# A change to a kernel

A Trainium2 kernel in raw Bass for eight cores. Each change is traced through the code before it is run; then its result is given, and at the end why.

## The inputs

From the reference program:

~~~python
kernel_name = 'mk_macaron_d2_jaxref_r8_62f761'
~~~

The reference program's inputs, by name, type and shape, before any split over the cores:

~~~text
L0_attn_x: float32 [4, 512, 128]
L0_attn_qkv_w: float32 [3072, 128]
L0_attn_out_w: float32 [128, 1024]
L0_attn_bias_p: float32 [16, 1, 1]
L0_attn_bias_a: float32 [16, 1, 1]
L0_attn_rope_freqs: float32 [32]
L0_ffn_gate_w: float32 [32, 128]
L0_ffn_gate_b: float32 [32]
L0_ffn_w1: float32 [32, 129, 512]
L0_ffn_w2: float32 [32, 513, 128]
L1_attn_Wq: float32 [128, 128]
L1_attn_Wk: float32 [128, 128]
L1_attn_Wv: float32 [128, 128]
L1_attn_Wo: float32 [128, 128]
L1_ffn_w_gate: float32 [352, 128]
L1_ffn_w_up: float32 [352, 128]
L1_ffn_w_down: float32 [128, 352]
~~~

## The kernel

This version passes the check below. Parts that the changes do not touch are left out, as marked.

~~~python
import math
from contextlib import ExitStack
import numpy as np
import concourse.bass as bass
from concourse import mybir
F32 = mybir.dt.float32
I32 = mybir.dt.int32
F32R = mybir.dt.float32r
ALU = mybir.AluOpType
ACT = mybir.ActivationFunctionType
AX = mybir.AxisListType
NCORES = 8
P = 128
B, S, D = 4, 512, 128
TB = S // P
TO = TB // 2
# ... lines 17 to 20 left out
NJ = 4
NR = E // NJ
NC1 = H1 // P
# ... lines 24 to 29 left out
NU = 8
# ... lines 31 to 37 left out
        self.e, self.sem, self.n = e, sem, 0
# ... lines 39 to 42 left out
def build(nc, a, out):
    ctx = ExitStack()
    with ctx:
        def sb(name, shape, dt=F32):
            return ctx.enter_context(nc.sbuf_tensor(name, shape, dt))
        def sem(name):
            return ctx.enter_context(nc.semaphore(name))
# ... lines 50 to 52 left out
        xo = sb("xo", [P, TO, D])
        xTo = sb("xTo", [P, SO])
        cst = sb("cst", [P, 80])
        gwT, mine, acol, pcol = cst[:, 0:E], cst[:, 32:34], cst[:, 34:50], cst[:, 50:66]
# ... lines 57 to 67 left out
        mTm = sb("mTm", [P, NJ, NR * NR])
        hTm = sb("hTm", [P, NC1, NJ, NR * NR])
        o_sb = sb("o_sb", [P, D])
        gat = sb("gat", [P, 4, S])
        prob, rest, hsb, expl = gat[:, 0, :], gat[:, 1, :], gat[:, 1, :], gat[:, 2, :]
# ... lines 73 to 85 left out
        st = sb("st", [P, TB, 6])
# ... lines 87 to 94 left out
        rsum = sb("rsum", [P, 2, NU])
        nmax = sb("nmax", [P, 4])
        sums = sb("sums", [P, 4])
        PS = ctx.enter_context(nc.psum_tensor("PS", [P, 8, 512], F32))
# ... lines 99 to 104 left out
        W2 = own(phase2, "W2", [P, E * NC1 * D])
        w2_sb = W2[:, :].rearrange("p (e c d) -> p e c d", e=E, c=NC1)
# ... lines 107 to 122 left out
        LOW = (low_bits[:, 0, :], low_bits[:, 1, :])
        COSP = (qcos[:, :], kcs[:, 0, :])
        SINP = (gat[:, 3, :], kcs[:, 1, :])
        HIGH = (scr[:, 5, :], gat[:, 1, :])
# ... lines 127 to 132 left out
        RB1 = own(phase2, "RB1", [P, TO, P])
        K4 = own(phase2, "K4", [P, 4, S], F32R)
        Q4 = own(phase2, "Q4", [P, 4, SO])
        wo1 = own(phase2, "wo1", [P, 4, D])
        wqk1 = own(phase2, "wqk1", [P, 2, 4, P])
        wv1 = own(phase2, "wv1", [P, D])
        phase2.close()
        phase1.close()
        QP1 = own(phase1, "QP1", [P, 4, 4, SO], F32R)
        SS1 = own(phase1, "SS1", [P, 3, S])
        VS1 = own(phase1, "VS1", [P, 4, 4, 4, 32])
        q_xs, q_m, q_e = (own(phase1, n, [P, 2, 2 * I4]) for n in ("q_xs", "q_m", "q_e"))
        q_sc, q_ri = (own(phase1, n, [P, 2, 2 * I4 // BLK]) for n in ("q_sc", "q_ri"))
        f_sg, f_h = (own(phase1, n, [P, 2, 2, I4]) for n in ("f_sg", "f_h"))
        f_hq = own(phase1, "f_hq", [P, 2, 2, I4P])
# ... lines 148 to 153 stand in the diff
        s_ldb, s_ldq = sem("expert_biases_loaded"), sem("wqkv_loaded")
        s_ldo = sem("wo0_loaded")
        s_w1 = [sem(f"w1_experts{g}_loaded") for g in range(NR)]
        s_w2 = [sem(f"w2_experts{g}_loaded") for g in range(NR)]
        s_ld1 = sem("attn1_weights_loaded")
        s_idt, s_io, s_hmk, s_zer, s_sl1 = (sem("ident_ready"), sem("iotas_ready"), sem("head_mask_ready"), sem("masks_zeroed"),
                                            sem("sel1_ready"))
        s_d1, s_dm = sem("key_minus_query_ready"), sem("causal_tables_ready")
        s_gwz, s_gw = sem("gate_pads_zeroed"), sem("gate_ready")
        s_st, s_ln, s_std, s_xn = sem("stats_ready"), sem("variance_ready"), sem("std_ready"), sem("xn_ready")
        s_tp, s_xT = sem("xT_in_psum"), sem("xT_ready")
        s_lg, s_nm, s_ex, s_C = sem("logits_ready"), sem("logit_max_ready"), sem("logit_exp_ready"), sem("C_ready")
        s_rct, s_rcc = sem("reciprocal_rows_in_psum"), sem("reciprocal_rows_ready")
        s_lgx, s_rc, s_CT2 = sem("logits_for_exp_ready"), sem("logit_sum_reciprocals_ready"), sem("CT_second_half_ready")
        s_ctp, s_CT, s_mps, s_mT = sem("CT_in_psum"), sem("CT_ready"), sem("merged_in_psum"), sem("merged_ready")
        s_h, s_hg, s_htp, s_hT = sem("hidden_in_psum"), sem("hidden_ready"), sem("hiddenT_in_psum"), sem("hiddenT_ready")
        s_ops, s_o, s_y0 = sem("expert_out_in_psum"), sem("expert_out_ready"), sem("moe_y_in_psum")
# ... lines 171 to 174 left out
        s_q1, s_qx, s_qh = sem("h0_scaled"), sem("quantised_x_ready"), [sem(f"quantised_h{p}_ready") for p in range(2)]
        s_h1x, s_h1a = sem("h1_part_scaled"), sem("h1_part_magnitude_ready")
        s_ga, s_up, s_sg, s_hm, s_tph, s_hqT, s_dn = (sem("gate_in_psum"), sem("up_in_psum"), sem("silu_ready"), sem("h_ready"), sem("hqT_in_psum"),
                                                sem("hqT_ready"), sem("down_in_psum"))
        s_eps, s_wo1z, s_xTo = sem("eps_ready"), sem("wo1_zeroed"), sem("own_xT_ready")
        s_fin, s_out = sem("out_tiles_ready"), sem("out_stored")
        block = ctx.enter_context(nc.Block())
        def end_stage(e):
            e.drain().then_inc(s_bar, 1)
        def wait_stage(e, k):
            at(e, s_bar, 5 * k)
        def barrier(e, k):
            end_stage(e)
            wait_stage(e, k)
        XN_BEFORE = (0, 4, 8, 12, 16, 20)
# ... lines 190 to 199 stand in the diff
            last.then_inc(s_ln, 1)
            e.wait_ge(s_std, l + 1)
            ch(e.reciprocal(rstd[:, 0:tiles], std[:, 0:tiles]))
        def ln_apply(e, src, tiles):
            for t in tiles:
                e.tensor_scalar(xn[:, t, :], src[:, t, :], mv[:, t, 0:1], rstd[:, t:t + 1], ALU.subtract, ALU.mult).then_inc(s_xn, 1)
        def ln_table(e, l):
            e.activation(warm[:, l:l + 1], eps[:, 0:1], ACT.Sqrt)
        def ln_act(e, l, tiles):
            e.wait_ge(s_ln, l + 1)
            e.activation(std[:, 0:tiles], mv[:, 0:tiles, 1], ACT.Sqrt, bias=eps[:, 0:1]).then_inc(s_std, 1)
            e.activation(warm[:, 6 + l:7 + l], eps[:, 0:1], ACT.Silu if l in (3, 5) else ACT.Exp)
            wait_stage(e, l)
        def keep_warm(e, bank, count):
            for _ in range(count):
                e.matmul(PS[:, bank, 0:P], ident[:, :], ident[:, :], start=True, stop=True)
        def xt_pe(e, l, k):
            for t in range(TB):
                e.wait_ge(s_xn, XN_BEFORE[l] + t + 1)
                last = e.transpose(PS[:, t // 2, t % 2 * P:(t % 2 + 1) * P], xn[:, t, :], ident[:, :])
                if t % 2:
                    last.then_inc(s_tp, 1)
        def xt_act(e, k):
            for i in range(2):
                e.wait_ge(s_tp, 2 * k + i + 1)
# ... lines 225 to 230 stand in the diff
            def hidden(half, g):
                e.wait_ge(s_w1[g], 16 * (r + 1))
                for j in range(NJ):
                    last = e.matmul(PS[32 * j:32 * j + NR, H_BANK[half], 0:HALF], mTm[:, j, NR * g:NR * g + NR],
                                    w1_sb[:, NJ * g + j, HALF * half:HALF * (half + 1)], start=False, stop=(g == NR - 1),
                                    skip_group_check=True)
                if g == NR - 1:
                    last.then_inc(s_h, 1)
            def hidden_t(half):
                e.wait_ge(s_hg, 2 * r + half + 1)
                for i in range(2):
                    c = 2 * half + i
# ... lines 243 to 249 stand in the diff
                                        w2_sb[:, NJ * g + j, c, :], start=False, stop=(final and c == chunks[-1]),
                                        skip_group_check=True)
                if final:
                    last.then_inc(s_ops, 1)
            if r == 0:
                e.wait_ge(s_ldc, 16)
                e.wait_ge(s_eps, 2)
            for bank in (LOGITS, LOGITS_EXP):
                e.matmul(PS[:, bank, :], ident[:, :], gb.broadcast_to([P, S]), start=True, stop=False, skip_group_check=True)
            if r == 1:
                keep_warm(e, 2, WARM_LN)
            xt_pe(e, 2 * r, k)
            if r == 0:
                e.wait_ge(s_gw, 1)
            else:
                keep_warm(e, 2, WARM_COPY)
            for bank, done in ((LOGITS, s_lg), (LOGITS_EXP, s_lgx)):
                for i in range(2):
                    e.wait_ge(s_xT, 2 * k + i + 1)
                    last = e.matmul(PS[:, bank, 2 * P * i:2 * P * (i + 1)], gwTp[:, :], xT[:, 2 * P * i:2 * P * (i + 1)],
                                    start=False, stop=(i == 1), skip_group_check=True)
                last.then_inc(done, 1)
# ... lines 272 to 274 left out
            for half in range(2):
                e.matmul(PS[:, H_BANK[half], 0:HALF], sel1[:, :], b1p[:, HALF * half:HALF * (half + 1)], start=True, stop=False,
                         skip_group_check=True)
            e.matmul(PS[:, 3, 0:D], sel1[:, :], b2p, start=True, stop=False, skip_group_check=True)
            if r == 1:
                keep_warm(e, 2, WARM_TOP8)
            e.wait_ge(s_C, r + 1)
            for t in range(TB):
                last = e.transpose(PS[:, CT_BANK[t // 2], t % 2 * P:(t % 2 + 1) * P], prob[:, t * P:(t + 1) * P], ident[:, :])
                if t % 2:
                    last.then_inc(s_ctp, 1)
            e.wait_ge(s_rc, r + 1)
            e.transpose(PS[:, LOGITS, 0:P], rc_rows, ident[:, :]).then_inc(s_rct, 1)
            keep_warm(e, 7, WARM_COPY - 1)
            for t in range(TB):
                e.wait_ge((s_CT, s_CT2)[t // 2], r + 1)
                last = e.matmul(PS[:, 6, 0:P], xn[:, t, :], CT[:, t, :], start=(t == 0), stop=(t == TB - 1))
            last.then_inc(s_mps, 1)
            e.wait_ge(s_mT, r + 1)
            if r == 0:
                for g in range(NR):
                    for half in range(2):
                        hidden(half, g)
                for half in range(2):
                    hidden_t(half)
                e.wait_ge(s_hT, 2)
# ... lines 301 to 307 stand in the diff
                for g in range(NR):
                    if g == NR // 2:
                        hidden_t(0)
                    hidden(1, g)
                e.wait_ge(s_hT, 3)
                for g in range(NR):
                    if g == NR // 2:
                        hidden_t(1)
                    expert_out(range(0, 2), g, False)
                e.wait_ge(s_hT, 4)
                for g in range(NR):
# ... lines 319 to 327 stand in the diff
            ln_act(e, 2 * r, TB)
            xt_act(e, k)
            e.wait_ge(s_nm, r + 1)
            e.wait_ge(s_lgx, r + 1)
            e.activation(expl, PS[:, LOGITS_EXP, :], ACT.Exp, bias=col[:, 0:1], accum_out=col[:, 1:2]).then_inc(s_ex, 1)
            e.wait_ge(s_ctp, 2 * r + 1)
            e.activation(gat[:, 2, 0:2 * P], PS[:, CT_BANK[0], 0:2 * P], ACT.Copy).then_inc(s_CT, 1)
            e.wait_ge(s_rct, r + 1)
            e.activation(rc_cols, PS[:, LOGITS, 0:P], ACT.Copy).then_inc(s_rcc, 1)
            if r == 0:
                prep_act(e)
            for half in range(2):
                e.wait_ge(s_h, 2 * r + half + 1)
                e.activation(hsb[:, HALF * half:HALF * (half + 1)], PS[:, H_BANK[half], 0:HALF], ACT.Gelu).then_inc(s_hg, 1)
            if r == 0:
# ... lines 343 to 347 left out
            e.activation(o_sb[:, :], PS[:, 3, 0:D], ACT.Copy, scale=col[:, 2:3]).then_inc(s_o, 1)
# ... lines 349 to 355 left out
        def moe_dve(e, ch, r):
            ln_dve(e, ch, 2 * r, x, TB)
            wait_stage(e, 2 * r)
            if r == 0:
                e.wait_ge(s_ldc, 16)
                e.wait_ge(s_gwz, 1)
                e.tensor_copy(gwTp[:, :].rearrange("p (j b) -> p j b", j=NJ)[:, :, 0:NR],
                              gwT.rearrange("p (r j) -> p j r", j=NJ)).then_inc(s_gw, 1)
# ... lines 364 to 372 left out
            e.scalar_tensor_tensor(prob, rest, BIG, expl, ALU.is_ge, ALU.mult).then_inc(s_C, 1)
            ch(e.reciprocal(col[:, 2:3], col[:, 1:2]))
            e.tensor_scalar(rc_rows, ident[:, :], 0.0, col[:, 2:3], ALU.mult, ALU.add).then_inc(s_rc, 1)
# ... lines 376 to 383 left out
            merged, rc = (v.rearrange("p (j b) -> p j b", j=NJ)[:, :, 0:NR] for v in (PS[:, 6, 0:P], rc_cols))
            e.tensor_tensor(mTm[:, :, 0::NR + 1], merged, rc, ALU.mult).then_inc(s_mT, 1)
            def hidden_copy(half):
                e.wait_ge(s_htp, 2 * r + half + 1)
                for i in range(2):
                    last = e.tensor_copy(hTm[:, 2 * half + i, :, 0::NR + 1],
                                         PS[:, HT_BANK[half], i * P:(i + 1) * P].rearrange("p (j b) -> p j b", j=NJ)[:, :, 0:NR])
                last.then_inc(s_hT, 1)
            if r == 0:
                prep_tables(e, ch)
                hidden_copy(0)
                hidden_copy(1)
                for h in range(16):
                    table(e, h)
            else:
                e.wait_ge(s_wq, 1)
                e.wait_ge(s_ldg[1], 16)
                weight_scale(e, ch, *gate_up(1))
                weight_round(e, ch, *gate_up(1))
                hidden_copy(0)
                e.wait_ge(s_wq, 2)
                e.wait_ge(s_ldg[0], 16)
# ... lines 406 to 414 stand in the diff
            ch(e.tensor_scalar(sc, sc, 1.0 / 6.0, 1e-12, ALU.mult, ALU.max))
            ch(e.reciprocal(ri, sc))
        def quant_magic(e, ch, src, ri, xs, ex, m):
            ch(e.scalar_tensor_tensor(xs, src, 1.0 - 2.0 ** -22, ri, ALU.mult, ALU.mult))
            ch(e.tensor_scalar(ex, xs.bitcast(I32), 0x7F800000, None, ALU.bitwise_and))
            return e.tensor_scalar(m, ex.bitcast(F32), 1.0, MAGIC, ALU.max, ALU.mult)
        def bc(sc, nb):
            return sc.unsqueeze(2).broadcast_to([sc.shape[0], nb, BLK])
        def blocks(v):
            return v.rearrange("p (n k) -> p n k", k=BLK)
        def weight_operands(rows, nb):
            n = nb * BLK
            return q8_sc[0:rows, 0:nb], q8_ri[0:rows, 0:nb], q8_xs[0:rows, 0:n], q8_e[0:rows, 0:n], q8_m[0:rows, 0:n]
        def weight_scale(e, ch, w, rows, nb):
            sc, ri, xs, ex, m = weight_operands(rows, nb)
            quant_scale(e, ch, blocks(w), sc, ri)
            ch(quant_magic(e, ch, blocks(w), bc(ri, nb), blocks(xs), blocks(ex.bitcast(I32)), blocks(m)))
        def weight_round(e, ch, w, rows, nb):
            sc, ri, xs, ex, m = weight_operands(rows, nb)
            ch(e.tensor_tensor(xs, xs, m, ALU.add))
# ... lines 435 to 447 left out
        def q_operands(r, kind, p):
            nt = UT[r]
            if kind == "x":
                src = dst = blocks(xn[:, nt * p:nt * p + nt, :].rearrange("p t d -> p (t d)"))
                n = nt * D
            else:
                src = blocks(f_h[:, p, 0:nt, :].rearrange("p t i -> p (t i)"))
                dst = f_hq[:, p, 0:nt, 0:I4].rearrange("p t (n k) -> p t n k", k=BLK)
                n = nt * I4
            return src, dst, [v[:, p, 0:n] for v in (q_xs, q_e, q_m)], [v[:, p, 0:n // BLK] for v in (q_sc, q_ri)]
        def quant_round(e, ch, r, kind, p):
            src, dst, (xs, ex, mm), (sc, ri) = q_operands(r, kind, p)
            nb = sc.shape[-1]
            ch(e.tensor_tensor(xs, xs, mm, ALU.add))
# ... lines 462 to 485 left out
        def fp4_pe(e, r):
            nt = UT[r]
            def gate_up(p):
# ... lines 489 to 494 left out
                if p == 0:
                    keep_warm(e, 6, WARM_COPY - 1)
# ... lines 497 to 504 left out
            def down(p):
# ... lines 506 to 513 left out
                keep_warm(e, 1 - p, 2)
                for k in range(nt):
                    e.wait_ge(s_hqT, h_tile(r, p, k) + 1)
                    for c in range(3):
                        last = e.matmul(PS[:, 1 - p, k * D:(k + 1) * D], f_hT[:, p, k, c, :], wd[:, c, :],
                                        start=(c == 0), stop=(c == 2), skip_group_check=True)
                last.then_inc(s_dn, 1)
            keep_warm(e, 6, WARM_QUANT[r])
            for p in range(2):
                gate_up(p)
            keep_warm(e, 6, WARM_H[r])
# ... lines 525 to 545 left out
        def fp4_dve(e, ch, r, l, src_x):
            nt = UT[r]
            def scale(kind, p):
                src, dst, (xs, ex, mm), (sc, ri) = q_operands(r, kind, p)
                quant_scale(e, ch, src, sc, ri)
                return quant_magic(e, ch, src, bc(ri, sc.shape[-1]), blocks(xs), blocks(ex.bitcast(I32)), blocks(mm))
# ... lines 552 to 582 left out
            for i, (k, cols) in enumerate(h1_parts(r)):
# ... lines 584 to 587 left out
                ch(e.scalar_tensor_tensor(t, m, CLAMP, xs, ALU.max, ALU.add))
# ... lines 589 to 592 left out
            for p in range(2):
                e.wait_ge(s_dn, 2 * r + p + 1)
                xv = src_x[:, nt * p:nt * p + nt, :].rearrange("p t d -> p (t d)")
                last = e.scalar_tensor_tensor(xv, PS[:, 1 - p, 0:nt * D], 0.5, xv, ALU.mult, ALU.add)
# ... lines 597 to 603 left out
        BOTH = ("scores_in_psum", "scores_ready", "exp_ready", "recip_ready", "recip_spread", "probsT_in_psum",
# ... lines 605 to 613 left out
        def g_(w, n):
            return names[(w, n)]
        HB = (2, 4)
        NB = (8, 4)
# ... lines 618 to 633 left out
        def score_bank(w, U):
            return U % 2 if w == 0 or U < NU else (0, 1, 4)[U % 3]
        def wait_evac(e, w, U):
            if U < 0:
                return
            n, u = divmod(U, NU)
# ... lines 640 to 642 left out
            else:
                e.wait_ge(g_(w, "probsT_ready"), n * (NU - len(late)) + sum(v not in late for v in range(u + 1)))
        def evac(e, w, n, u):
            e.wait_ge(g_(w, "probsT_in_psum"), n * NU + u + 1)
# ... lines 647 to 650 left out
            src = PS[:, 2 + u % 2, 0:nk * P].rearrange("p (k m) -> p k m", k=nk)
            if u in DVE_EVAC[w]:
                e.tensor_copy(dst, src).then_inc(g_(w, "probsT_ready_dve"), 1)
            else:
                e.activation(dst, src, ACT.Copy).then_inc(g_(w, "probsT_ready"), 1)
# ... lines 656 to 664 left out
        def att_pe(e, w):
            def scores(n, u):
                U = n * NU + u
                bank = score_bank(w, U)
                if w == 1 and U == NU:
                    e.wait_ge(g_(1, "k_low"), 3)
                else:
                    at(e, g_(w, "scores_ready"), U - 1 if w == 0 or U < NU else U - 2)
# ... lines 673 to 704 left out
            def v_proj(n):
                if n >= EARLY_V:
                    e.wait_ge(g_(0, "q_rotated"), min(n + 3, NB[0]))
                for t in range(TB):
                    last = e.matmul(PS[:, v_bank(n), t * P:(t + 1) * P], xT[:, t * P:(t + 1) * P], wqkv[:, n, 2, :], start=True, stop=True,
                                    skip_group_check=True)
                last.then_inc(g_(0, "v_in_psum"), 1)
            def proj1(n, k):
                if (n, k) in ((2, 1), (3, 0)):
                    e.wait_ge(g_(1, QK[k] + "_low"), 1)
                rhs = (xTo, xT)[k]
                e.matmul(qk1_bank(n, k), wqk1[:, k, n, :], rhs[:, :], start=True, stop=True)\
                    .then_inc(g_(1, QK[k] + "_in_psum"), 1)
            def probs_t(n, u):
                U = n * NU + u
                wait_evac(e, w, U - 2)
                if w == 1 and n == 0:
                    keep_warm(e, 2 + u % 2, WARM_STEP)
                e.wait_ge(g_(w, "exp_ready"), U + 1)
# ... lines 724 to 726 left out
            def pv(n, k):
                if k == 0:
                    wait_evac(e, w, (n + 1) * NU - 1)
                    if DVE_EVAC[w]:
                        wait_evac(e, w, n * NU + DVE_EVAC[w][-1])
# ... lines 732 to 737 left out
                for h in range(HB[w]):
                    lhs = V0(n)[:, k, M * h:M * h + M] if w == 0 else VS1[:, n, k, h, :]
                    last = e.matmul(PS[M * h:M * h + M, 6, q0:q1], lhs, PT[w][n % 2][:, h, k, q0:q1],
                                    start=(k == 0), stop=(k == 3), skip_group_check=True)
# ... lines 742 to 753 left out
            def y(n):
                e.wait_ge(g_(w, "outT_ready"), n + 1)
                if (w, n) == (1, 0):
                    e.wait_ge(g_(1, "k_low"), 4)
                y_tiles(n, range(QT[w]))
            def y_tiles(n, tiles):
                rhs = wo1[:, n, :] if w == 1 else wo0[:, n, :]
                for t in tiles:
                    last = e.matmul(PS[:, 7, t * P:(t + 1) * P], OT[:, t * P:(t + 1) * P], rhs,
                                    start=(n == 0 and t == 0), stop=(n == NB[w] - 1), skip_group_check=True)
                last.then_inc(g_(w, "y_in_psum"), 1)
            N = NB[w]
            if w == 0:
                keep_warm(e, 7, 10)
                xt_pe(e, 1, 1)
                keep_warm(e, 7, WARM_COPY)
                e.wait_ge(s_ldq, 16)
                e.wait_ge(s_xT, 4)
                proj(0, 1)
                proj(0, 0)
                v_proj(0)
                proj(1, 1)
# ... lines 776 to 782 stand in the diff
                e.wait_ge(s_xT, 8)
                proj1(0, 1)
                e.wait_ge(s_xTo, 1)
# ... lines 786 to 797 stand in the diff
            if w == 0:
# ... lines 799 to 804 stand in the diff
                e.wait_ge(g_(1, "all_v_ready"), 1)
            for n in range(N):
                for u in range(NU):
                    ahead = n * NU + u + (3 if w == 1 and n * NU + u >= NU - 2 else 2)
                    while done <= min(ahead, N * NU - 1):
                        scores(done // NU, done % NU)
                        done += 1
                    if w == 0:
                        if u in (0, 2) and n + 2 < N:
                            proj(n + 2, 1 if u == 0 else 0)
                        if n == 0 and u in (1, 3):
                            v_proj(2 + u // 2)
                        if u == 7 and n >= EARLY_V:
                            v_proj(n)
                    for k in range(4):
                        if n >= 1 and u == PV_AT[k]:
                            pv(n - 1, k)
                    if n >= 1 and u == RSUMS_AT:
                        rsums(n - 1)
                    if n >= 2 and u == Y_AT:
                        y(n - 2)
                    if u >= T_LAG:
# ... lines 827 to 835 stand in the diff
                e.wait_ge(g_(w, "v_ready"), N)
                e.wait_ge(g_(w, "outT_ready"), N - 1)
                M = P // HB[w]
                nk = TB if w == 0 else KEYS[i] // P
                for k in range(nk):
                    for h in range(HB[w]):
                        lhs = V0(N - 1)[:, k, M * h:M * h + M] if w == 0 else VS1[:, N - 1, k, h, :]
                        last = e.matmul(PS[M * h:M * h + M, bank, 0:q1 - q0], lhs, PT[w][(N - 1) % 2][:, h, k, q0:q1],
                                        start=(k == 0), stop=(k == nk - 1), skip_group_check=True)
                last.then_inc(g_(w, "out_in_psum"), 1)
                if i == 0:
                    rsums(N - 1)
            for i, (q0, q1, bank) in enumerate(LAST[w]):
                e.wait_ge(g_(w, "outT_ready"), N + i)
                y_tiles(N - 1, range(q0 // P, q1 // P))
        SCALED = (2, 3)
        def scaled_buffer(w):
            return lambda U: (SS, SS1)[w][:, U % SCALED[w], :]
        def att_act(e, w):
            N = NB[w]
            scaled = scaled_buffer(w)
            def exps(n, u):
                U = n * NU + u
# ... lines 859 to 861 left out
                e.activation(PP[:, u % 4, 0:wd_], scaled(U)[:, 0:wd_], ACT.Exp, bias=nmax[:, u % 4:u % 4 + 1],
                             scale=-1.0, accum_out=sums[:, u % 4:u % 4 + 1]).then_inc(g_(w, "exp_ready"), 1)
# ... lines 864 to 879 left out
            def high(n, k):
                e.wait_ge(g_(0, QK[k] + "_ready"), n + 1)
                wait_stacked(e, k, n - 1)
                if k == 1:
                    at(e, g_(0, "scores_in_psum"), (n - 1) * NU)
# ... lines 885 to 910 left out
            for n in range(N):
                for u in range(NU):
                    exps(n, u)
                    m, v = divmod(n * NU + u - EVAC_LAG, NU)
# ... lines 915 to 920 left out
                    if w == 0:
# ... lines 922 to 925 left out
                        for m, k in {0: {0: ((1, 1),), 2: ((1, 0),), 5: ((2, 1),)}, 1: {0: ((2, 0),), 5: ((3, 1),), 7: ((3, 0),)}}\
                                .get(n, {5: ((n + 2, 1),), 7: ((n + 2, 0),)}).get(u, ()):
                            if m < N:
                                high(m, k)
            for u in range(NU - EVAC_LAG, NU):
                evac(e, w, N - 1, u)
                if w == 0 and u == NU - 2:
                    v_copy(N - 1)
            rsums(N - 1)
        SWAPPED = ((0, 1), (1, 1), (1, 0))
        def add(e, n, k):
            e.wait_ge(g_(0, QK[k] + "_rotated"), n + 1)
            e.tensor_tensor(K_FIRST if (n, k) == (0, 1) else cos_part(n, k), cos_part(n, k), sin_part(n, k),
                            ALU.subtract if (n, k) in SWAPPED else ALU.add).then_inc(g_(0, QK[k] + "_ready"), 1)
# ... lines 940 to 947 left out
        def att_dve(e, ch, w):
            N = NB[w]
            ns = SCALED[w]
            scaled = scaled_buffer(w)
            def recip(n, u):
                e.reciprocal(rsum[:, n % 2, u:u + 1], sums[:, u % 4:u % 4 + 1]).then_inc(g_(w, "recip_ready"), 1)
            def step(n, u):
                U = n * NU + u
                e.wait_ge(g_(w, "scores_in_psum"), U + 1)
                if U >= ns:
                    e.wait_ge(g_(w, "exp_ready"), U - ns + 1)
                    recip((U - ns) // NU, (U - ns) % NU)
# ... lines 960 to 969 left out
                e.tensor_tensor_reduce(scaled(U)[:, 0:wd_], PS[:, score_bank(w, U), 0:wd_], bias, scale=scale, scalar=BIG, op0=ALU.add,
                                       op1=ALU.min, accum_out=nmax[:, u % 4:u % 4 + 1]).then_inc(g_(w, "scores_ready"), 1)
            def out_t(n):
                e.wait_ge(g_(w, "out_in_psum"), n + 1)
                e.wait_ge(g_(w, "rsum_ready"), n + 1)
                at(e, g_(w, "y_in_psum"), n)
                wd_ = QT[w] * P
                e.tensor_tensor(OT[:, 0:wd_], PS[:, 6, 0:wd_], RS[:, 0:wd_], ALU.mult).then_inc(g_(w, "outT_ready"), 1)
# ... lines 978 to 1004 left out
            if w == 0:
# ... lines 1006 to 1010 left out
                add(e, 0, 0)
# ... lines 1012 to 1014 left out
            else:
# ... lines 1016 to 1019 left out
                ch(e.tensor_scalar(xo3, xt3[:, 1:3, :], mine[:, 1:2], None, ALU.mult))
                e.scalar_tensor_tensor(xo3, xt3[:, 0::3, :], mine[:, 0:1], xo3, ALU.mult, ALU.add).then_inc(s_xTo, 1)
# ... lines 1022 to 1024 left out
            for n in range(N):
                for u in range(NU):
                    step(n, u)
                    if w == 0:
                        if n == 0 and u == 0:
                            add(e, 1, 1)
                            cos_only(1, 0)
                        k_at = 3 if n == 0 else 2
                        for k, part in {k_at: ((1, 0), (1, 1), (1, 2)), 4: ((0, 0), (0, 1)), 5: ((0, 2),)}.get(u, ()):
                            if n + 2 < N:
                                rope(n + 2, k, part)
                    if w == 1:
                        split = {0: (1, 1), 1: (1, 0), 2: (2, 0), 3: (2, 1), 5: (3, 0), 6: (3, 1)}
                        if n == 0 and u in split:
                            low1(*split[u])
                        if n == 0 and u in (0, 2):
                            mask_first((2 + u // 2,))
                    m, v = divmod(n * NU + u - ns, NU)
                    if m >= 0 and v in DVE_EVAC[w]:
                        evac(e, w, m, v)
                    if u == OUT_AT and n >= 2:
                        out_t(n - 2)
# ... lines 1047 to 1064 stand in the diff
            ch(e.tensor_tensor(xv, PS[:, 7, 0:QT[w] * P], xv, ALU.add))
        def att_pool(e, ch, w):
            N = NB[w]
            def spread(n):
                e.wait_ge(g_(w, "recip_ready"), (n + 1) * NU)
                at(e, g_(w, "rsum_in_psum"), n)
                shape = [P, QT[w], HB[w], P // HB[w]]
                e.tensor_tensor(RBW[w][:, :, :].rearrange("p t (h m) -> p t h m", h=HB[w]),
                                rsum[:, n % 2, 0:NU].rearrange("p (h t) -> p t h", t=QT[w]).unsqueeze(3).broadcast_to(shape),
                                one[:, 0:1].unsqueeze(2).unsqueeze(3).broadcast_to(shape), ALU.mult).then_inc(g_(w, "recip_spread"), 1)
            def masks(n):
                e.wait_ge(g_(1, "q_low"), n + 1)
                shape = [P, 4, SO]
                e.tensor_tensor(QP1[:, n, :, :], Q4[:, n, :].unsqueeze(1).broadcast_to(shape),
                                hmask4[:, :].unsqueeze(2).broadcast_to(shape), ALU.mult).then_inc(g_(1, "q_masked"), 1)
            if w == 0:
                sin_pool(e, 0, 1)
                add(e, 0, 1)
                sin_pool(e, 1, 1)
                low(e, 1, 1)
                sin_pool(e, 1, 0)
# ... lines 1086 to 1092 stand in the diff
                                  V1[:, :, 32 * n:32 * n + 32].rearrange("p k (j d) -> p k j d", j=4)).then_inc(g_(1, "v_ready"), 1)
                    if n == 0:
                        masks(1)
            for n in range(N):
                if n >= 1:
                    spread(n - 1)
                if n + 2 < N:
                    if w == 1:
                        masks(n + 2)
                    else:
                        for k in (1, 0):
                            add(e, n + 2, k)
                            low(e, n + 2, k)
            spread(N - 1)
        def stacks(e, n, k, part):
            src = (HIGH[k], LOW[k])[part]
            e.wait_ge(g_(0, QK[k] + ("_high", "_low")[part]), n)
            for h in range(2):
                if k == 0:
                    p0 = 64 * part
                    e.dma_start(QS0[n % 2][p0:p0 + 64, h, :].bitcast(F32), src[h::2, :]).then_inc(g_(0, "q_stacked"), 16)
                else:
                    dst = (KH0, KL0)[part][n % 2]
                    for c in (0, 64):
                        e.dma_start(dst[c:c + 64, h, :].bitcast(F32), src[h::2, :]).then_inc(g_(0, "k_stacked"), 16)
        def att0_sp(e):
            done = 0
            for n in range(1, NB[0]):
# ... lines 1121 to 1124 left out
                while done < NR - 2 and (done + 1) * NJ * H1 <= heads * WIN:
                    e.wait_ge(g_(0, "scores_ready"), heads * TB)
                    w1_load(e, done)
                    done += 1
            e.wait_ge(g_(0, "out_in_psum"), EARLY_V)
            w1_load(e, NR - 1)
            for g in range(done, NR - 3):
                e.wait_ge(g_(0, "scores_ready"), -(-(g + 1) * NJ * H1 // WIN) * TB)
# ... lines 1133 to 1141 left out
            w1_load(e, NR - 3)
            e.wait_ge(g_(0, "scores_in_psum"), 7 * NU)
            w2_load(e, 1)
            e.wait_ge(g_(0, "scores_ready"), 8 * NU)
            w1_load(e, NR - 2)
            e.wait_ge(g_(0, "scores_in_psum"), 8 * NU)
            w2_load(e, 5)
            e.wait_ge(g_(0, "out_in_psum"), 7)
            for g in (2, 3, 4):
                w2_load(e, g)
            e.wait_ge(g_(0, "out_in_psum"), 9)
            for g in (6, 7):
                w2_load(e, g)
            e.wait_ge(g_(0, "outT_ready"), NB[0] + 1)
            fp4_load(e, 0)
        def fp4_load(e, half):
            e.dma_start(wraw[0:GR, 4 * half:4 * half + 4, :], a["wgu"][half].rearrange("(j p) d -> p j d", p=GR)).then_inc(s_ldg[half], 16)
        def w1_load(e, g):
            n = NJ * H1
            e.dma_start(W1[:, n * g:n * (g + 1)], a["w1"][g]).then_inc(s_w1[g], 16)
# ... lines 1162 to 1167 stand in the diff
                            pattern=[[-1, P]], channel_multiplier=1).then_inc(s_idt, 1)
            e.memset(mTm[:, :, :], 0.0).then_inc(s_zer, 1)
            e.memset(hTm[:, :, :, :], 0.0).then_inc(s_zer, 1)
            ch(e.memset(sel1[:, :], 0.0))
            e.wait_ge(s_idt, 1)
            e.tensor_copy(sel1[:, :].rearrange("p (j b) -> p j b", j=NJ)[:, :, 0:NR],
                          ident[0:E, 0:E].rearrange("p (r j) -> p j r", j=NJ)).then_inc(s_sl1, 1)
            e.iota(cosT[:, :], [[1, S]], base=0, channel_multiplier=0, allow_small_or_imprecise_dtypes=True).then_inc(s_io, 1)
            ch(e.iota(dist[:, :], [[1, WIN]], base=-3 * P, channel_multiplier=-1, allow_small_or_imprecise_dtypes=True))
            for c in range(2):
                e.affine_select(out=d1[:, c, :], in_=dist[:, c * WIN // 2:(c + 1) * WIN // 2], compare_op=ALU.is_ge, fill=-1e30,
                                base=3 * P - c * WIN // 2, pattern=[[-1, WIN // 2]], channel_multiplier=1).then_inc(s_d1, 1)
            ch(e.memset(hmask[:, :], 1.0))
            ch(e.affine_select(out=hmask[:, :], in_=hmask[:, :], compare_op=ALU.is_ge, fill=0.0, base=0,
                               pattern=[[-8, 16]], channel_multiplier=1))
# ... lines 1183 to 1190 left out
        def prep_tables(e, ch):
# ... lines 1192 to 1195 left out
            ch(e.tensor_scalar(k, ang, 1.0 / TWO_PI, RND, ALU.mult, ALU.add))
            ch(e.tensor_scalar(k, k, RND, None, ALU.subtract))
            ch(e.scalar_tensor_tensor(r, k, -C1, ang, ALU.mult, ALU.add))
            ch(e.scalar_tensor_tensor(r, k, -C2, r, ALU.mult, ALU.add))
            ch(e.scalar_tensor_tensor(r, k, -C3, r, ALU.mult, ALU.add))
            ch(e.tensor_scalar(ang, r, math.pi / 2, None, ALU.add))
            ch(e.tensor_scalar(k, ang, math.pi, -TWO_PI, ALU.is_gt, ALU.mult))
            ch(e.tensor_tensor(ang, ang, k, ALU.add))
# ... lines 1204 to 1209 left out
            ch(e.tensor_reduce(hmask4[:, :], hmask[:, :].rearrange("p (c j) -> p j c", j=4), AX.X, ALU.add))
            for h in range(2):
                ch(e.tensor_reduce(parity[:, h:h + 1], ident[:, h::2], AX.X, ALU.add))
# ... lines 1213 to 1219 left out
            for o in range(TO):
                for core in (1, 0):
                    for p0, p1, src in window(P * (TB - 1 - OWN[core][o]), KEYS[o]):
                        dst = Dm[:, KEYS[0] * o + p0:KEYS[0] * o + p1]
                        if core:
                            ch(e.tensor_scalar(dst, src, mine[:, 1:2], None, ALU.mult))
                        else:
                            ch(e.scalar_tensor_tensor(dst, src, mine[:, 0:1], dst, ALU.mult, ALU.add))
# ... lines 1228 to 1236 left out
            e.wait_ge(s_trig, 1)
            e.activation(cosT[:, :], scr[:, 0, :], ACT.Sin).then_inc(s_trg, 1)
            e.activation(sinT[:, :], scr[:, 2, :], ACT.Sin).then_inc(s_trg, 1)
        def prep_pe(e):
            e.wait_ge(s_wq, 1)
            for c in range(3):
                last = e.transpose(PS[:, 6, c * P:(c + 1) * P], wdraw_p[:, c * P:(c + 1) * P], ident[:, :])
            last.then_inc(s_wtp, 1)
            for half, bank in ((1, 2), (0, 1)):
                e.wait_ge(s_wq, 3 - half)
                for j in range(4):
                    last = e.transpose(PS[:, bank, j * GR:(j + 1) * GR], wraw[0:GR, 4 * half + j, :], ident[0:GR, 0:GR])
                last.then_inc(s_wtp, 1)
        @block.sync
        def _(sp):
# ... lines 1252 to 1259 stand in the diff
            att0_sp(sp)
            wait_stage(sp, 2)
            barrier(sp, 3)
            sp.wait_ge(s_wo1z, 1)
            sp.dma_start(wqk1[:, :, :, :], a["Wqk"].rearrange("k p n m -> p k n m")).then_inc(s_ld1, 16)
            sp.dma_start(wv1[:, :], a["Wv"]).then_inc(s_ld1, 16)
            for j in range(4):
                sp.dma_start(wo1[32 * j:32 * j + 8, :, :], a["Wo"].rearrange("(g j d) n -> j d g n", j=4, d=8)[j]).then_inc(s_ld1, 16)
            barrier(sp, 4)
            barrier(sp, 5)
            for t in range(TO):
                sp.wait_ge(s_fin, t + 1)
                sp.dma_start(out[t], xo[:, t, :]).then_inc(s_out, 16)
            sp.wait_ge(s_out, 16 * TO)
        @block.gpsimd
        def _(pool):
            ch = Chain(pool, s_pool)
            pool.memset(gwTp[:, :], 0.0).then_inc(s_gwz, 1)
            pool.memset(one[:, :], 1.0).then_inc(s_eps, 1)
            pool.memset(eps[:, :], LN_EPS).then_inc(s_eps, 1)
            pool.wait_ge(s_eps, 2)
            consts_pool(pool, ch)
# ... lines 1282 to 1287 stand in the diff
            barrier(pool, 4)
            att_pool(pool, ch, 1)
            barrier(pool, 5)
            fp4_pool(pool, ch, 1)
        @block.scalar
        def _(act):
            act.dma_start(cst[:, :], a["cst"]).then_inc(s_ldc, 16)
            act.dma_start(b12[:, :], a["b12"]).then_inc(s_ldb, 16)
            act.wait_ge(s_eps, 2)
            ln_table(act, 0)
            moe_act(act, 0, 0)
            end_stage(act)
            ln_act(act, 1, TB)
            att_act(act, 0)
            ln_table(act, 2)
            end_stage(act)
# ... lines 1304 to 1327 left out
        def _(dve):
# ... lines 1329 to 1340 left out
            fp4_dve(dve, ch, 1, 5, xo)
def kernel(**inputs):
# ... lines 1343 to 1353 left out
    w1, w2 = t["L0_ffn_w1"], t["L0_ffn_w2"]
    gate_b = _np.zeros((NJ, 32), _np.float32)
    gate_b[:, 0:NR] = t["L0_ffn_gate_b"].reshape(NR, NJ).T
    shared = {
        "wqkv": _np.concatenate([qk, v], axis=2),
        "wo0": t["L0_attn_out_w"].reshape(D, 8, P).transpose(2, 1, 0),
        "w1": w1[:, 0:D].reshape(NR, NJ, D, P, NC1).transpose(0, 2, 1, 4, 3).reshape(NR, D, NJ * H1),
        "w2": w2[:, 0:H1].reshape(NR, NJ, P, NC1 * D).transpose(0, 2, 1, 3).reshape(NR, P, NJ * NC1 * D),
        "b12": _np.concatenate([w1[:, D].reshape(E, P, NC1).transpose(0, 2, 1).reshape(E, H1), w2[:, H1]], axis=1),
# ... lines 1363 to 1372 left out
    for c in range(NCORES):
        mine = cst.copy()
        mine[:, 32 + c % 2] = 1.0
        xp = t["L0_attn_x"][c // 2].reshape(TB, P, D).transpose(1, 0, 2).reshape(P, TB * D)
        maps.append({**shared, "in_x": _np.ascontiguousarray(xp), "in_cst": mine})
# ... lines 1378 to 1387 left out
~~~

## The check

Each version is built for the chip and then run in the instruction-level simulator with its race detector on. The run must end, and the outputs must be finite and agree with the reference within bounds. A version can fail by a data race, a semaphore race, a deadlock, NaN or inf, wrong values, a read of memory that it has not written, or a refusal by the build. The simulator fills memory that was never written with NaN and refuses most reads of bytes that still belong to an earlier tile. The race detector takes semaphore waits and drains, with what follows from them, as order. Queue order serves between TensorE's matmuls and transposes, except in the row-tile case below; on another engine it does not order a compute instruction's write after an earlier compute instruction's read, whatever the distance. It also counts as data races, when nothing orders them, two engines on one PSUM bank and 32-partition quadrant, reads included; two matmuls from different row tiles of one tiling mode into one bank and quadrant; and two Pool instructions in which different Q7 cores both read or both write the same 16 partitions, the cores being counted from each operand's start partition. A wait on an engine's compute instruction covers its earlier compute instructions. Most reads of SBUF or PSUM bytes last written under another tensor's name are refused, padding included.

## Change 1, to the kernel above

~~~diff
--- before.py
+++ after.py
@@ -148,6 +148,7 @@
         f_hT = own(phase1, "f_hT", [P, 2, 2, 3, P])
         phase1.close()
         s_bar = sem("stage_ended")
+        s_w2h = sem("w2_experts7_second_half_loaded")
         s_dve, s_pool = sem("dve_own"), sem("pool_own")
         s_ldx, s_ldc = sem("x_loaded"), sem("constants_loaded")
         s_ldd, s_ldg = sem("fp4_down_loaded"), [sem(f"fp4_{n}_loaded") for n in ("gate", "up")]
@@ -190,10 +191,13 @@
         def ln_dve(e, ch, l, src, tiles):
             ln_stats(e, ch, l, src, tiles)
             ln_apply(e, src, range(tiles))
+        def ln_tiles(e, src, tiles):
+            for t in tiles:
+                last = e.bn_stats(st[:, t, :], src[:, t, :])
+            return last
         def ln_stats(e, ch, l, src, tiles):
-            for t in range(tiles):
-                last = e.bn_stats(st[:, t, :], src[:, t, :])
-            last.then_inc(s_st, 1)
+            if l not in (1, 3):
+                ln_tiles(e, src, range(tiles)).then_inc(s_st, 1)
             e.wait_ge(s_st, l + 1)
             for t in range(tiles):
                 last = e.bn_aggr(mv[:, t, :], st[:, t, :])
@@ -225,6 +229,7 @@
                 e.activation(xT[:, 2 * P * i:2 * P * (i + 1)], PS[:, i, 0:2 * P], ACT.Copy).then_inc(s_xT, 1)
         WARM_LN, WARM_COPY, WARM_TOP8, WARM_QUANT, WARM_H, WARM_STEP = 3, 4, 5, (22, 14), (28, 10), 3
         HALF = H1 // 2
+        Y0_BANK = (7, 4)
         LOGITS, LOGITS_EXP = 4, 5
         CT_BANK, HT_BANK, H_BANK = (5, 2), (2, 5), (1, 0)
         def moe_pe(e, r, k):
@@ -243,7 +248,10 @@
                     last = e.transpose(PS[:, HT_BANK[half], i * P:(i + 1) * P], hsb[:, c * P:(c + 1) * P], ident[:, :])
                 last.then_inc(s_htp, 1)
             def expert_out(chunks, g, final):
-                e.wait_ge(s_w2[g], 16 * (r + 1))
+                if (r, g, chunks[0]) == (0, NR - 1, 2):
+                    e.wait_ge(s_w2h, 16)
+                else:
+                    e.wait_ge(s_w2[g], 16 * (r + 1))
                 for c in chunks:
                     for j in range(NJ):
                         last = e.matmul(PS[32 * j:32 * j + NR, 3, 0:D], hTm[:, c, j, NR * g:NR * g + NR],
@@ -301,7 +309,11 @@
                 for g in range(NR):
                     if g >= NR // 2:
                         keep_warm(e, 7, WARM_COPY)
-                    expert_out(range(NC1), g, g == NR - 1)
+                    if g < NR - 1:
+                        expert_out(range(NC1), g, False)
+                    else:
+                        expert_out(range(0, 2), g, False)
+                        expert_out(range(2, NC1), g, True)
             else:
                 for g in range(NR):
                     hidden(0, g)
@@ -319,9 +331,10 @@
                     expert_out(range(2, 4), g, g == NR - 1)
             e.wait_ge(s_o, r + 1)
             for t in range(TB):
-                last = e.matmul(PS[:, 7, t * P:(t + 1) * P], prob[:, t * P:(t + 1) * P], o_sb[:, :], start=True, stop=True,
-                                skip_group_check=True)
-            last.then_inc(s_y0, 1)
+                last = e.matmul(PS[:, Y0_BANK[t // 2], t % 2 * P:(t % 2 + 1) * P], prob[:, t * P:(t + 1) * P], o_sb[:, :], start=True,
+                                stop=True, skip_group_check=True)
+                if t % 2:
+                    last.then_inc(s_y0, 1)
             if r == 1:
                 prep_pe(e)
         def moe_act(e, r, k):
@@ -406,9 +419,12 @@
                 weight_scale(e, ch, *gate_up(0))
                 hidden_copy(1)
                 weight_round(e, ch, *gate_up(0))
-            e.wait_ge(s_y0, r + 1)
-            xv = x[:, :, :].rearrange("p t d -> p (t d)")
-            ch(e.scalar_tensor_tensor(xv, PS[:, 7, :], 0.5, xv, ALU.mult, ALU.add))
+            for i in range(2):
+                e.wait_ge(s_y0, 2 * r + i + 1)
+                xv = x[:, 2 * i:2 * i + 2, :].rearrange("p t d -> p (t d)")
+                ch(e.scalar_tensor_tensor(xv, PS[:, Y0_BANK[i], 0:2 * P], 0.5, xv, ALU.mult, ALU.add))
+                last = ln_tiles(e, x, range(2 * i, 2 * i + 2))
+            last.then_inc(s_st, 1)
         MAGIC = 1.5 * 2.0 ** 22
         def quant_scale(e, ch, src, sc, ri):
             ch(e.tensor_reduce(sc, src, AX.X, ALU.max, apply_absolute_value=True))
@@ -776,7 +792,7 @@
                 v_proj(1)
                 proj(1, 0)
             else:
-                keep_warm(e, 7, 8)
+                keep_warm(e, 7, 5)
                 xt_pe(e, 4, 3)
                 keep_warm(e, 7, WARM_COPY)
                 e.wait_ge(s_ld1, 16 * 6)
@@ -786,12 +802,10 @@
                 proj1(0, 0)
                 proj1(1, 1)
                 proj1(1, 0)
-                proj1(2, 0)
                 for t in range(TB):
                     last = e.matmul(PS[:, 3, t * P:(t + 1) * P], xT[:, t * P:(t + 1) * P], wv1[:, :], start=True, stop=True,
                                     skip_group_check=True)
                 last.then_inc(g_(1, "v_in_psum"), 1)
-                proj1(3, 1)
             scores(0, 0)
             scores(0, 1)
             done = 2
@@ -799,6 +813,8 @@
                 e.wait_ge(g_(0, "v_ready"), 2)
                 e.wait_ge(s_ldo, 16)
             else:
+                proj1(2, 0)
+                proj1(3, 1)
                 proj1(2, 1)
                 proj1(3, 0)
                 e.wait_ge(g_(1, "k_low"), 2)
@@ -827,9 +843,12 @@
                         probs_t(n, u - T_LAG)
                     elif n >= 1:
                         probs_t(n - 1, NU + u - T_LAG)
+            if w == 1:
+                y(N - 2)
             for u in range(NU - T_LAG, NU):
                 probs_t(N - 1, u)
-            y(N - 2)
+            if w == 0:
+                y(N - 2)
             for i, (q0, q1, bank) in enumerate(LAST[w]):
                 for u in (max(v for v in range(NU) if v % QT[w] < q1 // P), *DVE_EVAC[w]):
                     wait_evac(e, w, (N - 1) * NU + u)
@@ -1047,18 +1066,23 @@
             for v in DVE_EVAC[w]:
                 if v + ns >= NU:
                     evac(e, w, N - 1, v)
-            for u in range(NU - ns, NU):
-                e.wait_ge(g_(w, "exp_ready"), (N - 1) * NU + u + 1)
-                recip(N - 1, u)
-            out_t(N - 2)
+            def recip_rest():
+                for u in range(NU - ns, NU):
+                    e.wait_ge(g_(w, "exp_ready"), (N - 1) * NU + u + 1)
+                    recip(N - 1, u)
+            if w == 0:
+                recip_rest()
+                out_t(N - 2)
+            else:
+                out_t(N - 2)
+                recip_rest()
+                ch(e.tensor_scalar(xo[:, :, :], x[:, 1:3, :], mine[:, 1:2], None, ALU.mult))
+                ch(e.scalar_tensor_tensor(xo[:, :, :], x[:, 0::3, :], mine[:, 0:1], xo[:, :, :], ALU.mult, ALU.add))
             for i, (q0, q1, bank) in enumerate(LAST[w]):
                 e.wait_ge(g_(w, "out_in_psum"), N + i)
                 e.wait_ge(g_(w, "rsum_ready"), N)
                 e.wait_ge(g_(w, "y_in_psum"), N - 1)
                 e.tensor_tensor(OT[:, q0:q1], PS[:, bank, 0:q1 - q0], RS[:, q0:q1], ALU.mult).then_inc(g_(w, "outT_ready"), 1)
-            if w == 1:
-                ch(e.tensor_scalar(xo[:, :, :], x[:, 1:3, :], mine[:, 1:2], None, ALU.mult))
-                ch(e.scalar_tensor_tensor(xo[:, :, :], x[:, 0::3, :], mine[:, 0:1], xo[:, :, :], ALU.mult, ALU.add))
             e.wait_ge(g_(w, "y_in_psum"), N + 1)
             xr = (x, xo)[w]
             xv = xr[:, :, :].rearrange("p t d -> p (t d)")
@@ -1086,7 +1110,6 @@
                 add(e, 1, 0)
                 low(e, 1, 0)
             else:
-                ch(e.memset(VS1[:, :, :, :, :], 0.0))
                 e.wait_ge(g_(1, "all_v_ready"), 1)
                 for n in range(N):
                     e.tensor_copy(VS1[:, n, :, :, 0:8],
@@ -1162,6 +1185,10 @@
         def w2_load(e, g):
             n = NJ * NC1 * D
             e.dma_start(W2[:, n * g:n * (g + 1)], a["w2"][g]).then_inc(s_w2[g], 16)
+        def w2_halves(e, g):
+            src = a["w2"][g].rearrange("p (j c d) -> p j c d", j=NJ, c=NC1)
+            for c, done in ((0, s_w2[g]), (2, s_w2h)):
+                e.dma_start(w2_sb[:, NJ * g:NJ * (g + 1), c:c + 2, :], src[:, :, c:c + 2, :]).then_inc(done, 16)
         def consts_pool(e, ch):
             ch(e.memset(ident[:, :], 0.0))
             e.affine_select(out=ident[:, :], in_=ident[:, :], compare_op=ALU.not_equal, fill=1.0, base=0,
@@ -1252,8 +1279,9 @@
             sp.dma_start(x[:, :, :].rearrange("p t d -> p (t d)"), a["x"]).then_inc(s_ldx, 16)
             for g in range(NR):
                 w1_load(sp, g)
-            for g in range(NR):
+            for g in range(NR - 1):
                 w2_load(sp, g)
+            w2_halves(sp, NR - 1)
             sp.dma_start(wqkv[:, :, :, :].rearrange("p n k m -> p n (k m)"), a["wqkv"].rearrange("n p m -> p n m")).then_inc(s_ldq, 16)
             sp.dma_start(wo0[:, :, :], a["wo0"]).then_inc(s_ldo, 16)
             barrier(sp, 1)
@@ -1282,6 +1310,8 @@
             barrier(pool, 1)
             att_pool(pool, ch, 0)
             barrier(pool, 2)
+            pool.wait_ge(s_h, 4)
+            ch(pool.memset(VS1[:, :, :, :, :], 0.0))
             barrier(pool, 3)
             pool.memset(wo1[:, :, :], 0.0).then_inc(s_wo1z, 1)
             fp4_pool(pool, ch, 0)
~~~

### Trace

1. Hunks in order.
 - New semaphore `s_w2h`.
 - `ln_tiles` split out; `ln_stats` skips bn_stats for l = 1 and 3.
 - `Y0_BANK = (7, 4)`.
 - `expert_out` waits on `s_w2h` for (r 0, g 7, chunks from 2); the r = 0 loop splits g = 7.
 - y0 goes to banks 7 and 4, with two `s_y0` increments per r.
 - The MoE tail on DVE updates x in halves, runs bn_stats and increments `s_st`.
 - Warm count in attention 1 goes from 8 to 5.
 - `proj1(2,0)` and `proj1(3,1)` move behind `scores(0,0)` and `scores(0,1)`.
 - For w = 1, `y(N-2)` precedes the last `probs_t`.
 - For w = 1, DVE `out_t(N-2)` precedes the last recips, and the xo mix moves before the LAST loop.
 - The VS1 memset moves from stage 4 to the stage after barrier 2, behind `s_h >= 4`.
 - `w2_halves` loads group 7 in two DMAs.

2. `s_st` counts. MoE 0 start gives 1 (l = 0), its tail 2, and `ln_stats` for l = 1 waits 2. MoE 1 start gives 3, its tail 4, and l = 3 waits 4. Then l = 4 gives 5 and l = 5 gives 6. Every wait is `l + 1`, so the counts agree. The skipped passes are l = 1 (four tiles, as `ln_act(act, 1, TB)`) and l = 3 on x.

3. Does the tail's bn_stats overwrite `st` while bn_aggr still reads it? bn_aggr's last carries `s_ln`, ACT waits for it and posts `s_std`, and DVE waits `s_std` before the reciprocal. That orders the reads before the writes. bn_stats reads x after the `ch(...)` write. The body of Chain is left out; its use throughout is as a wait on its own increment. The second half of x is disjoint from the first.

4. y0 banks. t = 0, 1 go to bank 7 at columns 0 and 128; t = 2, 3 go to bank 4. `s_y0` per r: 1, 2, then 3, 4. DVE waits `2 * r + i + 1`, the same numbers. While DVE reads bank 7, PE writes bank 4. Bank 4 is LOGITS, last read by ACT into `rc_cols` with `s_rcc`. DVE needs `rc_cols` for mTm and posts `s_mT`, which PE waits for long before y0; the DVE wait itself lies in left-out lines, but `rc_cols` is an operand there. After r = 1, `prep_pe` writes banks 6, 2 and 1, none of them 4 or 7. The next stage's bank 7 warming faces the same DVE read of bank 7 as before; the PE block's barrier is left out.

5. w2 halves. Destination `w2_sb[:, 28:32, c:c+2, :]` is [128, 4, 2, 128]; the source has the same shape and each run is 256 contiguous elements. `s_w2[7]` reaches 16 from the first half. `expert_out(range(0,2), 7, False)` waits 16 on it, and `expert_out(range(2,4), 7, True)` has `chunks[0] == 2` and waits `s_w2h` at 16. At r = 1 a full `w2_load` takes `s_w2[7]` to 32, and `16 * (r + 1)` is 32. No value can be met by another DMA. The later overwrite is behind SP's barrier 1 and so behind PE's reads. `stop` falls on c = 3, and `s_ops` is posted once.

6. VS1. `s_h` gets two increments per r, so 4 means both r = 1 hidden halves are complete and PE is done with w1. VS1 starts 16 KiB + 6 KiB into phase1 (QP1 is 4·4·256·4 bytes, SS1 is 3·512·4) and spans 8 KiB. W1 is E·H1·4 = 64 KiB. W1's place is left out; if it opens phase1, VS1 lies wholly over dead W1. Its DMAs were waited for by PE. The q_*, f_* buffers follow VS1 in the same opening, so the stage-3 quantisation does not touch its zeros. Pool still has `barrier(pool, 3)` and `barrier(pool, 4)` before copying into VS1. The wait cannot hang: PE's route to the hidden matmuls needs nothing from Pool in that stage in the printed lines.

7. Moved projections. Per-bank facts: V is bank 3; scores U = 0, 1 use banks 0, 1. `scores` at U = 8 uses bank 4 and waits `k_low` 3; `y` uses bank 7 and waits `k_low` 4; the wait `k_low` 2 stands before the warm writes in banks 2 and 3. This suggests keys in 4, 2 and 7, leaving 5 and 6 for queries of 256 columns, so two queries may share a bank. Question: if (1,0) and (2,0) share one, what separates DVE's `low1(1,0)` from PE's `proj1(2,0)`? `low1(1,0)` runs after `step(0,1)`, which waits `scores_in_psum` 2. Formerly that covered `proj1(2,0)`; now the projection is issued after that score. It would then rest on the count `low1` waits for.

8. `qk1_bank` and `low1` are left out, so step 7 stays open. Other layouts are harmless: if q2 and q3 share a bank, `low1(2,0)` follows `step(0,2)`, whose scores PE issues after all the projections. The order of counts is unchanged: q0, q1, q2, q3 and k0, k1, k3, k2. `scores(0,0)` needs only K0 and the first masks, which DVE makes before its loop. V is still issued before the scores, so `all_v_ready` is not stalled.

9. `y(2)` early. PE waits `outT_ready` 3. DVE posts it in `out_t(2)`, which needs `out_in_psum` 3 (pv(2) in trip n = 3) and `y_in_psum` 2, both earlier on PE, and `rsum_ready` 3, which ACT posts behind PE's earlier transposes. Before `out_t(2)`, DVE runs `evac(e, w, N - 1, v)` for v ≥ 5, which waits for `probsT_in_psum`. If such a v is also ≥ 8 − T_LAG, PE has not yet issued that transpose and both wait. `DVE_EVAC` and `T_LAG` are left out; with v ≤ 4 the loop is empty and nothing waits.

10. The reordered recips wait on exps that ACT issues inside its loop, before its tail evacs. Pool's `spread(3)` waits 32, reached after `out_t(2)`; no cycle there. xo is written through `ch` before its later use, and x is not altered in this stage for w = 1.

11. Ranking. No printed line gives a certain fault. The riskiest access is `proj1(2,0)` against `low1(1,0)` (a race only if the banks are shared), then the early `y(2)` (a deadlock only with a late DVE evac). The new VS1 memset is closed by `pool.wait_ge(s_h, 4)`, and y0 in bank 4 by `s_mT`. The forecast is a pass, with the bank race as the main alternative.

Verdict before the run: it passes the check (chance of passing: 62 in 100).

### Result

The version passed the check. It also gave the right result on a Trainium2 chip.

## Why change 1 passed

A near version failed with a semaphore race:

~~~text
SemaphoreRace: PE (I-1482) waits for semaphore $126 w2_experts7_loaded >= 16, which can be met by SP (I-68) (incremented it to 16) and also by SP (I-69) (incremented it to 32): on hardware the wait may pass after either.
~~~

From that version to this one:

~~~diff
--- before.py
+++ after.py
@@ -149,4 +149,5 @@
         phase1.close()
         s_bar = sem("stage_ended")
+        s_w2h = sem("w2_experts7_second_half_loaded")
         s_dve, s_pool = sem("dve_own"), sem("pool_own")
         s_ldx, s_ldc = sem("x_loaded"), sem("constants_loaded")
@@ -248,5 +249,8 @@
                 last.then_inc(s_htp, 1)
             def expert_out(chunks, g, final):
-                e.wait_ge(s_w2[g], 16 * (r + (1 if g < NR - 1 else chunks[0] // 2 + 1 if r == 0 else 2)))
+                if (r, g, chunks[0]) == (0, NR - 1, 2):
+                    e.wait_ge(s_w2h, 16)
+                else:
+                    e.wait_ge(s_w2[g], 16 * (r + 1))
                 for c in chunks:
                     for j in range(NJ):
@@ -1184,6 +1188,6 @@
         def w2_halves(e, g):
             src = a["w2"][g].rearrange("p (j c d) -> p j c d", j=NJ, c=NC1)
-            for c in (0, 2):
-                e.dma_start(w2_sb[:, NJ * g:NJ * (g + 1), c:c + 2, :], src[:, :, c:c + 2, :]).then_inc(s_w2[g], 16)
+            for c, done in ((0, s_w2[g]), (2, s_w2h)):
+                e.dma_start(w2_sb[:, NJ * g:NJ * (g + 1), c:c + 2, :], src[:, :, c:c + 2, :]).then_inc(done, 16)
         def consts_pool(e, ch):
             ch(e.memset(ident[:, :], 0.0))
~~~

The riskiest place is the split load of expert group 7. `w2_halves` issues two DMAs from SP with nothing between them, and in round 0 PE consumes the halves separately. It holds because each half has its own semaphore: `for c, done in ((0, s_w2[g]), (2, s_w2h))`. PE reads chunks 0 and 1 behind `e.wait_ge(s_w2[g], 16 * (r + 1))`, that is 16, and chunks 2 and 3 behind `e.wait_ge(s_w2h, 16)`. Only one DMA can satisfy either wait. The round 1 load lifts `s_w2[7]` to 32, which the round 1 wait expects.

The near version put both halves on `s_w2[g]` and waited 16, then 32. The message names PE's wait for `w2_experts7_loaded >= 16`, which SP's I-68 or I-69 can meet. The rule comes from the message. The Trainium skill's DMA page gives the hardware reason: a DMA's 16 counts arrive from engines that finish independently, so two DMAs in flight on one semaphore can fill a count of 16 before the first has landed. PE could then multiply by weights not yet loaded; that consequence was not run. The chip run reported is of the passing version.

The trace in hindsight. The forecast was right. Step 5 decided it: "No value can be met by another DMA" is exactly what the near version lacked. Recounted, the waits are 16 and 16 in round 0 and 32 in round 1, as stated. Steps 7 and 8 rested on the left-out `qk1_bank` and `low1`, and step 9 on the left-out `DVE_EVAC` and `T_LAG`; step 6 guessed W1's place. The pass settles these for the simulator: no race was reported on the moved projections or the VS1 memset, and the early `y(N - 2)` did not deadlock. The layouts themselves remain unseen.

To carry over. When one load is split into two DMAs whose parts are consumed separately, check that every increment a wait does not count is ordered after that wait or after the increments it counts; two in flight on one semaphore make the lower threshold ambiguous.
